# A change to a kernel

A Trainium2 kernel in raw Bass. Each change is traced through the code before it is run; then its result is given, and at the end why.

## The inputs

From the reference program:

~~~python
kernel_name = 'mk_conv_preact_d2_conv_nchw384_34d6cf'
~~~

The reference program's inputs, by name, type and shape:

~~~text
x: float32 [8, 384, 64, 64]
L0_conv_Wq: float32 [384, 384]
L0_conv_bq: float32 [384]
L0_conv_Wk: float32 [384, 384]
L0_conv_bk: float32 [384]
L0_conv_Wv: float32 [384, 384]
L0_conv_bv: float32 [384]
L0_conv_Wfc: float32 [384, 384]
L0_conv_bfc: float32 [384]
L1_conv_fft_filter: float32 [384, 8, 5]
L1_conv_w_in: float32 [384, 384]
L1_conv_w_dw: float32 [384, 1, 3, 3]
L1_conv_w_out: float32 [384, 192]
~~~

## The kernel

This version passes the check below. Parts that the changes do not touch are left out, as marked.

~~~python
import math
import numpy as np
import concourse.bass as bass
from concourse import mybir
from contextlib import ExitStack
B, C, H, W = 8, 384, 64, 64
NTOK = H * W
P = 128
KB = C // P
CHUNK = 512
NCH = NTOK // CHUNK
ROWS = CHUNK // W
TPC = CHUNK // P
NT = NCH * TPC
HEADS, HD = 6, 64
HALF = C // 2
ROT = HALF // 2
GROUP = C // 32
# ... lines 19 to 31 stand in the diff
GBLOCKS = [(k, m) for m in range(KB) for k in range(KB) if abs(k - m) <= 1]
def rotary_tables():
    inv = (np.float32(1.0) / np.float32(THETA) ** (np.arange(0, HALF, 2, dtype=np.float32) / np.float32(HALF))).astype(np.float32)
    part = np.arange(P)
    rows = (np.arange(NT)[None, :] * (P // W) + part[:, None] // W).astype(np.float32)
# ... lines 37 to 46 left out
def patch_basis():
# ... lines 48 to 50 left out
    for u in range(n):
        for v in range(n // 2 + 1):
# ... lines 53 to 62 left out
            for f in (np.cos(ang), np.sin(ang)):
                norm = np.sqrt((f ** 2).sum())
# ... lines 65 to 94 left out
def build_program(nc, x, wqkv_t, bqk, bv, wfc_t, bfc, filt, w_in_t, w_dw, w_out_t,
                  cos_h, sin_h, cs_w, mats, gavg, rowpick, out, images=B):
# ... lines 97 to 99 left out
    x_v = x.rearrange("b (k p) (c n) -> b p k c n", p=P, n=CHUNK)
    out_v = out.rearrange("b (k p) (c n) -> b p k c n", p=P, n=CHUNK)
    x1_dram = nc.dram_tensor("x1_scratch", (images, C, NTOK), fp32, kind="Internal").ap()
    x1_v = x1_dram.rearrange("b (k p) (c n) -> b p k c n", p=P, n=CHUNK)
    ctx = ExitStack()
    with ctx:
        def sb(name, shape, dt=fp32):
            return ctx.enter_context(nc.sbuf_tensor(name, shape, dt))
        def sem(name):
            return ctx.enter_context(nc.semaphore(name))
        t_cosh = sb("t_cosh", [P, NT, ROT])
        t_sinh = sb("t_sinh", [P, NT, ROT])
        t_csw = sb("t_csw", [P, 2, ROT])
        t_mats = sb("t_mats", [P, 5, P])
        ident, headmask, phi, phi_t, sel = (t_mats[:, j, :] for j in range(5))
# ... lines 115 to 126 left out
        wdw = sb("wdw", [P, KB, TAPS])
        wout_hi = sb("wout_hi", [P, 2, C], fp32r)
        wout_lo = sb("wout_lo", [P, 2, C], fp32r)
        g_hi = sb("g_hi", [P, CHUNK], fp32r)
# ... lines 131 to 137 stand in the diff
        dev = sb("dev", [P, 2, KB])
        gmean = sb("gmean", [P, 2, KB])
        gvar = sb("gvar", [P, 2, KB])
        gstd = sb("gstd", [P, 2, KB])
# ... lines 142 to 148 left out
        q_all = big[:, 0:NT * C].rearrange("p (t c) -> p t c", c=C)
# ... lines 150 to 163 left out
        (kvfix, kdiag, kv_t), (qt_lo, ), (xa, ) = overlay(
            [("kvfix", [P, KB, P], fp32), ("kdiag", [P, KB, P], fp32), ("kv_t", [P, KB, P], fp32)],
            [("qt_lo", [P, 2, KB, CHUNK], fp32r)],
            [("xa", [P, 2, KB, CHUNK], fp32)])
# ... lines 168 to 175 left out
        bank = [ctx.enter_context(nc.psum_tensor(f"bank{j}", [P, 512], fp32)) for j in range(8)]
        KVB = 6
        ABANK = ((0, 1, 2), (3, 4, 7))
        DFTB, INVB, OUTB = 2, 3, 4
        ACCB = (6, 7, 5)
# ... lines 181 to 189 left out
        s_xa = [sem(f"s_xa{j}") for j in range(2)]
# ... lines 191 to 217 left out
        s_res = sem("s_res")
# ... lines 219 to 226 left out
        s_img = sem("s_img")
        s_brd = sem("s_brd")
        s_tap = sem("s_tap")
        s_padd = sem("s_padd")
        s_ptap = sem("s_ptap")
        s_dw = sem("s_dw")
        s_gel = sem("s_gel")
        s_gate = sem("s_gate")
        s_rnd = sem("s_rnd")
        s_rest = sem("s_rest")
        s_past = sem("s_past")
        AHEAD = {s_lo: 6, s_xfree: 2, s_rope: 2, s_v: 2, s_kv: 2, s_tp: 6, s_ql: 2, s_qnp: 1, s_res: 6, s_t: 2,
                 s_dft: 2, s_f: 2, s_inv: 2, s_img: 2, s_x1s: 2, s_out: 6, s_elu: 2, s_qn: 1,
                 s_gate: 2, s_gel: 2, s_rest: 2, s_st[0]: 16, s_st[1]: 16}
# ... lines 241 to 243 left out
        def within(edge, a, b, off=0):
            return edge is None or a <= edge + off < b
        def chunk_of(view, i, c):
            return view[ds(i, 1), :, :, ds(c, 1), :].rearrange("b p k c n -> (b p) k (c n)")
        SPLIT = [(0, HALF, HD ** -0.5), (HALF, 2 * HALF, 1.0), (2 * HALF, 3 * HALF, HD ** -0.5),
                 (3 * HALF, 4 * HALF, 1.0), (4 * HALF, 6 * HALF, 1.0)]
        TG = 2
        NCST = 7
        def slot_of(q):
# ... lines 253 to 263 stand in the diff
            def first_load(c):
                sp.dma_start(first_x[:, c], x_v[0, :, :, c, :]).then_inc(s_first[c], 16)
            sp.dma_start(w_raw[:, :, :], wqkv_t.rearrange("(k p) n -> p k n", p=P)).then_inc(s_raw, 16)
            for c in range(3):
                first_load(c)
            sp.wait_ge(s_split, 1)
            sp.dma_start(w_raw[:, 0, C:3 * C], bqk[0:1, :].to_broadcast([P, 2 * C])).then_inc(s_raw, 16)
            sp.dma_start(w_raw[:, :, 0:C], w_in_t.rearrange("(k p) n -> p k n", p=P)).then_inc(s_raw, 16)
            for dst, src in ((t_mats, mats), (t_gavg, gavg), (t_rowpick, rowpick), (bfc_c, bfc), (wdw, w_dw),
                             (wout_raw, w_out_t)):
                sp.dma_start(dst[:], src).then_inc(s_cst, 16)
            sp.wait_ge(s_init, 1)
            sp.dma_start(fsel[0:filt.shape[0], :], filt).then_inc(s_cst, 16)
            for c in range(3, NCH):
                first_load(c)
            for c in range(2):
                sp.dma_start(xa[:, c], x_v[0, :, :, c, :]).then_inc(s_xa[c], 16)
            for dst, src in ((t_csw, cs_w), (t_cosh, cos_h), (t_sinh, sin_h)):
                sp.dma_start(dst[:], src).then_inc(s_tab, 16)
            sp.dma_start(bv_bc[:], bv[0:1, :].to_broadcast([P, C])).then_inc(s_late, 16)
            sp.dma_start(wfc[:], wfc_t.rearrange("(k p) n -> p k n", p=P)).then_inc(s_late, 16)
            def wait(sem, value):
                sp.wait_ge(sem, value)
                sp.sem_inc(s_past, 1)
            for i in range(images):
                def load_next(c, h, par):
                    wait(s_stat, i * 8 + c + (NCH - 1))
                    wait(s_st[par], (i * 8 + 1) * 16)
                    sp.dma_start(xr[:, par], chunk_of(x_v, (i + 1) & (images - 1), c)).then_inc(s_xr[par], 16)
                load_next(0, 0, 0)
                load_next(1, 0, 1)
                def load_a(c, h, edge, par):
                    wait(s_lo, (i * 16 + c) * 3 + 9)
                    sp.dma_start(xa[:, par], chunk_of(x_v, i, c + 2)).then_inc(s_xa[par], 16)
                    load_next(c + 2, h + 1, par)
                steps(NCH - 2, load_a)
                def part_b(c, h, edge, par):
                    if within(edge, 0, NCH, -2):
                        wait(s_res, (i * 16 + c) * 3 + 3)
                        sp.dma_start(chunk_of(x1_v, i, c - 2), xr[:, par]).then_inc(s_st[par], 16)
                    if within(edge, 0, NCH):
                        wait(s_x1s, i * 8 + c + 1)
                        wait(s_st[par], (i * 8 + h + 1) * 16)
                        if edge in (0, 1):
                            wait(s_stat, i * 8 + c + (2 * NCH - 1))
                        sp.dma_start(xr[:, par], chunk_of(x_v, i, c)).then_inc(s_xr[par], 16)
                steps(NCH + 2, part_b)
                wait(s_x1s, i * 8 + (NCH + 2))
                def load_c(c, h, par):
                    wait(s_lo, (i * 16 + c + NCH) * 3 + 3)
                    wait(s_st[par], (i * 8 + h + 2) * 16)
                    sp.dma_start(xa[:, par], chunk_of(x1_v, i, c)).then_inc(s_xa[par], 16)
                for u in range(2):
                    wait(s_out, (i * 16 + (NCH - 1 + u)) * 3 + 6)
                    load_c(u, 0, u)
# ... lines 319 to 327 stand in the diff
                        sp.dma_start(chunk_of(out_v, i, c - 2), xr[:, par]).then_inc(s_st[par], 16)
                    if within(edge, 0, NCH):
                        wait(s_st[par], (i * 8 + h + 5) * 16)
# ... lines 331 to 337 stand in the diff
            nc.gpsimd.memset(fsel[:], 0.0)
            nc.gpsimd.memset(ones_f[:], 1.0)
            nc.gpsimd.memset(vt[:, :, :, P:P + 1], 1.0)
# ... lines 341 to 343 left out
            def low_part(m, k, par, patches=False):
                gp.wait_ge(s_hi, m * 3 + (k + 1))
                dst, src, hi = x_lo[:, par, k], xa[:, par, k], x_hi[:, par, k].bitcast(fp32)
                if patches:
                    dst, hi = (ap.rearrange("p (w r s) -> p w r s", r=ROWS, s=16) for ap in (dst, hi))
                    src = by_patches(src)
                nc.gpsimd.tensor_tensor(dst, src, hi, ALU.subtract).then_inc(s_lo, 1)
# ... lines 351 to 357 left out
            for i in range(images):
                rotated_sum(i * NT, 0)
                def part_a(c, h, edge, par):
                    T = (i * 8 + c) * 4
                    for j in range(TPC):
                        if j < KB and within(edge, 0, NCH, 1):
                            low_part(i * 16 + c + 1, j, 1 - par)
                        if j < TPC - 1 or within(edge, 0, NCH, 1):
# ... lines 366 to 369 left out
                def times_ksum(c, par):
                    n = i * 8 + c
                    gp.wait_ge(s_tp, n * 3 + 3)
                    nc.gpsimd.tensor_tensor(qn[:, par], q_all[:, ds(c * 4, 4), :],
                                            kbc[:, :].unsqueeze(1).to_broadcast([P, TPC, C]), ALU.mult)\
                        .then_inc(s_prod, 1)
                gp.wait_ge(s_tp, i * NCH * 3 + 3)
                nc.gpsimd.tensor_tensor(qn[:, 0, 0:TG], q_all[:, 0:TG, :],
                                        kbc[:, :].unsqueeze(1).to_broadcast([P, TG, C]), ALU.mult).then_inc(s_prod, 1)
                def part_b(c, h, edge, par):
# ... lines 380 to 382 left out
                    nc.gpsimd.tensor_tensor(qn[:, par, 0:TG].rearrange("p t (h d) -> p (t h) d", d=HD),
                                            q_all[:, ds(c * 4, TG), :].rearrange("p t (h d) -> p (t h) d", d=HD),
                                            nrm[:, 0:TG * HEADS].unsqueeze(2).to_broadcast([P, TG * HEADS, HD]), ALU.mult)\
                        .then_inc(s_qnp, 1)
                    if within(edge, 0, NCH, 1):
# ... lines 388 to 397 left out
                def add_product(c, q):
                    n = i * 8 + c
                    gp.wait_ge(s_tap, n * POOL_TAPS + (q + 1))
                    if q > 1:
                        gp.wait_ge(s_padd, n * (POOL_TAPS - 1) + (q - 1))
                    nc.gpsimd.tensor_tensor(prod[:, 0], prod[:, 0], prod[:, slot_of(q)], ALU.add).then_inc(s_padd, 1)
                def part_c(c, h, edge, par):
# ... lines 405 to 411 stand in the diff
        @block.scalar
        def _(act):
            act.wait_ge(s_init, 1)
            def normalise(loads, par):
                act.wait_ge(s_xa[par], loads * 16)
                for k in range(KB):
                    nc.scalar.activation(xa[:, par, k], xa[:, par, k], ACT.Identity, bias=shift[:, 1, k:k + 1],
                                         scale=rstd[:, 1, k:k + 1]).then_inc(s_nrm, 1)
            def high_part(m, par, patches=False):
                act.wait_ge(s_xfree, m + 1)
                for k in range(KB):
                    act.wait_ge(s_nrm, m * 3 + (k + 1))
                    dst, src = x_hi[:, par, k], xa[:, par, k]
                    if patches:
                        dst, src = dst.rearrange("p (w r s) -> p w r s", r=ROWS, s=16), by_patches(src)
                    nc.scalar.activation(dst, src, ACT.Copy).then_inc(s_hi, 1)
# ... lines 428 to 441 left out
            for i in range(images):
                tile_a(i * NT, 0)
                def part_a(c, h, edge, par):
                    T = (i * 8 + c) * 4
                    for j in range(TPC):
                        if j == 0 and within(edge, 0, NCH, 1):
                            high_part(i * 16 + c + 1, 1 - par)
                        if j < TPC - 1 or within(edge, 0, NCH, 1):
# ... lines 450 to 471 left out
                def copy_img(T, c, j):
                    act.wait_ge(s_inv, T + 3)
                    dst = filt_img[:, :, ds(c * ROWS + 1, ROWS), 1 + 16 * j:17 + 16 * j]
                    src = bank[INVB][:, 0:C].rearrange("p (k r s) -> p k r s", k=KB, s=16)
                    nc.scalar.activation(dst, src, ACT.Copy).then_inc(s_img, 1)
                def gelu(c, last):
                    n = i * 8 + c
                    act.wait_ge(s_gate, n * 2 + 2)
                    act.wait_ge(s_dw, dw_count(i, c, (8, 2), last))
                    nc.scalar.activation(gel[HD:P, 1], bank[ACCB[2]][0:HD, :], ACT.Gelu).then_inc(s_gel, 1)
                    act.wait_ge(s_dw, dw_count(i, c, (8, 0), last))
                    nc.scalar.activation(gel[:, 0], bank[ACCB[0]][:, :], ACT.Gelu).then_inc(s_gel, 1)
                def round_gated(c):
# ... lines 485 to 488 left out
                    nc.scalar.activation(g_half[0:HD, :], bank[ACCB[2]][HD:P, :], ACT.Copy).then_inc(s_rnd, 1)
                    act.wait_ge(s_gate, n * 2 + 4)
                    nc.scalar.activation(g_hi[:, :], bank[ACCB[1]][:, :], ACT.Copy).then_inc(s_rnd, 1)
                def product(c, q, first=False):
                    n = i * 8 + c
                    if q == 0:
                        act.wait_ge(s_img, n * 4 + 6)
                        if not first:
                            act.wait_ge(s_dw, dw_count(i, c - 1, (6, 2)))
                    if q != slot_of(q):
                        act.wait_ge(s_padd, n * (POOL_TAPS - 1) + slot_of(q))
                    nc.scalar.activation(prod[:, slot_of(q)].rearrange("p (r s) -> p r s", s=W),
                                         filt_img[:, 2, ds(c * ROWS + q // 3, ROWS), q % 3:q % 3 + W], ACT.Copy,
                                         scale=wdw[:, 2, q:q + 1]).then_inc(s_tap, 1)
# ... lines 503 to 507 left out
                def part_c(c, h, edge, par):
                    T = (i * 8 + c) * 4
                    tile, conv, gated = (within(edge, 0, NCH, -d) for d in range(3))
# ... lines 511 to 515 left out
                    if gated:
# ... lines 517 to 525 left out
                    if gated:
# ... lines 527 to 531 left out
                    if tile:
                        copy_t(T + 3, 1)
                        if within(edge, 0, NCH, 1) and edge != 0:
                            normalise(i * 8 + 5 + h + par, 1 - par)
# ... lines 536 to 542 stand in the diff
                steps(NCH + 2, part_c)
        @block.vector
        def _(dve):
            dve.wait_ge(s_init, 1)
# ... lines 547 to 555 left out
            def split(hi, lo, raw, scale):
                link(nc.vector.tensor_scalar(hi, raw, scale, None, ALU.mult))
                return nc.vector.scalar_tensor_tensor(lo, raw, scale, hi.bitcast(fp32), ALU.mult, ALU.subtract)
# ... lines 559 to 572 left out
            nc.vector.tensor_scalar(wout_lo[HD:P, 1], wout_hi[HD:P, 1].bitcast(fp32), 0.0, None, ALU.mult)
            for a, b, scale in SPLIT[:4]:
# ... lines 575 to 577 left out
                link(nc.vector.tensor_scalar(tmp, tmp, t_rowpick[:, 1:2], None, ALU.mult))
                ins = nc.vector.scalar_tensor_tensor(hi, hi.bitcast(fp32), t_rowpick[:, 0:1], tmp, ALU.mult, ALU.add)
# ... lines 580 to 582 left out
            def group_norm(f):
# ... lines 584 to 598 left out
                nxt(nc.vector.tensor_tensor(newt[:, :, :], dev[:, :, :], dev[:, :, :], ALU.mult), 3)
# ... lines 600 to 604 left out
                nxt(nc.vector.tensor_tensor(newt[:, :, :], rstd[:, :, :], rstd[:, :, :], ALU.mult), 7)
                nxt(nc.vector.tensor_tensor(newt[:, :, :], newt[:, :, :], gvar[:, :, :], ALU.mult), 8)
                nxt(nc.vector.tensor_scalar(newt[:, :, :], newt[:, :, :], -0.5, 1.5, ALU.mult, ALU.add), 9)
                nxt(nc.vector.tensor_tensor(rstd[:, :, :], rstd[:, :, :], newt[:, :, :], ALU.mult), 10)
                nxt(nc.vector.scalar_tensor_tensor(shift[:, :, :], gmean[:, :, :], -1.0, rstd[:, :, :], ALU.mult, ALU.mult), 11)
# ... lines 610 to 617 stand in the diff
                dve.wait_ge(s_xa[par], loads * 16)
                for k in range(KB):
                    nc.vector.tensor_scalar(xa[:, par, k], xa[:, par, k], gmean[:, s, k:k + 1],
                                            rstd[:, s, k:k + 1], ALU.subtract, ALU.mult).then_inc(s_nrm, 1)
            def rope(T, tile, p2):
                wide = [P, 2, ROT, 2]
                dve.wait_ge(s_elu, T + 1)
                tabs = [(t_cosh[:, ds(tile, 1), :].rearrange("p a f -> p (a f)"),
                         t_sinh[:, ds(tile, 1), :].rearrange("p a f -> p (a f)")),
                        (t_csw[:, 0, :], t_csw[:, 1, :])]
                for b in range(2):
                    dve.wait_ge(s_qkv, T * 3 + (b + 1))
                    src = bank[ABANK[p2][b]][:, 0:C].rearrange("p (s f r) -> p s f r", s=2, r=2)
                    for dst, tab in zip((t1, t2), tabs[b]):
                        ins = nc.vector.tensor_tensor(dst[:, p2, b].rearrange("p s (f r) -> p s f r", r=2), src,
                                                      tab.unsqueeze(1).unsqueeze(3).to_broadcast(wide), ALU.mult)
                ins.then_inc(s_rope, 1)
            def elu(T, tile, p2):
# ... lines 636 to 638 left out
                for s, dst in enumerate((qdst, kt[:, p2].rearrange("p (b f) -> p b f", b=2))):
                    ins = nc.vector.scalar_tensor_tensor(dst, t2[:, p2, :, s], 1.0, t1[:, p2, :, s], ALU.min, ALU.add)
# ... lines 641 to 644 left out
            rope(0, 0, 0)
            for i in range(images):
                def part_a(c, h, edge, par):
                    T = (i * 8 + c) * 4
                    if within(edge, 0, NCH, 1):
                        normalise(0, i * 8 + 1 + h + par, 1 - par)
                    for j in range(TPC):
# ... lines 652 to 657 left out
                        if j < TPC - 1 or within(edge, 0, NCH, 1):
                            rope(T + j + 1, c * 4 + (j + 1), (j + 1) % 2)
# ... lines 660 to 662 left out
                dve.wait_ge(s_kv, i * NT + (NT + 2))
# ... lines 664 to 666 left out
                for j in range(KB):
                    ins = nc.vector.tensor_scalar(kdiag[:, j], ident, ksum[:, j:j + 1], None, ALU.mult)
                ins.then_inc(s_kd, 1)
                dve.wait_ge(s_late, 32)
                for j in range(KB):
                    ins = nc.vector.scalar_tensor_tensor(kvfix[:, j], bv_bc[:, j * P:(j + 1) * P], ksum[:, j:j + 1],
                                                         kvp[:, j, 0:P], ALU.mult, ALU.add)
                ins.then_inc(s_kd, 1)
                dve.wait_ge(s_kd, i * 5 + 3)
                nc.vector.tensor_tensor(kvfix[:, :, :], kvfix[:, :, :], headmask.unsqueeze(1).to_broadcast([P, KB, P]),
                                        ALU.mult).then_inc(s_kd, 1)
                def divide_q(c, par):
# ... lines 679 to 689 left out
                    nc.vector.tensor_tensor(by_head[:, TG * HEADS:],
                                            q_all[:, ds(c * 4 + TG, TPC - TG), :].rearrange("p t (h d) -> p (t h) d", d=HD),
                                            nrm[:, TG * HEADS:].unsqueeze(2).to_broadcast([P, (TPC - TG) * HEADS, HD]),
                                            ALU.mult).then_inc(s_qn, 1)
                def low_q(c, par, blocks=range(KB)):
                    for j in blocks:
# ... lines 696 to 706 stand in the diff
                        else:
                            ins = nc.vector.tensor_tensor(xr[:, par, m], ps, xr[:, par, m], ALU.add)
                        ins.then_inc(s_res, 1)
                dve.wait_ge(s_ka, i * 5 + 1)
                dve.wait_ge(s_elu, i * NT + (NT + 2))
                nc.vector.tensor_tensor(qn[:, 0, TG:TPC], q_all[:, TG:TPC, :],
                                        kbc[:, :].unsqueeze(1).to_broadcast([P, TPC - TG, C]), ALU.mult).then_inc(s_kd, 1)
# ... lines 714 to 720 left out
                def part_b(c, h, edge, par):
                    if within(edge, 0, NCH, 1):
                        divide_q(c + 1, 1 - par)
                    if edge == NCH:
                        for m in range(KB):
                            residual(i * 16 + c - 1, i * 12 + 4 + h + par, 1 - par, True, blocks=(m,))
                            dve.wait_ge(s_res, (i * 16 + c) * 3 + (m + 4))
# ... lines 728 to 730 left out
                    if within(edge, 0, NCH, -1):
                        residual(i * 16 + c - 1, i * 12 + 4 + h + par, 1 - par, True)
                    if within(edge, 0, NCH, 1):
                        low_q(c + 1, 1 - par, (0, 1))
                    if within(edge, 0, NCH, -1):
                        dve.wait_ge(s_res, (i * 16 + c) * 3 + 6)
# ... lines 737 to 740 left out
                    if within(edge, 0, NCH, 1):
# ... lines 742 to 744 left out
                def times_filter(T, p2):
                    dve.wait_ge(s_dft, T + 3)
                    dve.wait_ge(s_inv, T + 1)
                    nc.vector.tensor_tensor(gb[:, p2], bank[DFTB][:, 0:C], fsel[:, :], ALU.mult).then_inc(s_f, 1)
                ORDER = [(dy, dx) for dy in (-1, 0, 1) for dx in (-1, 0, 1)]
                def tap(c, q, k, last=False):
                    n = i * 8 + c
                    dy, dx = ORDER[q]
# ... lines 753 to 759 stand in the diff
                            dve.wait_ge(s_padd, (n + 1) * (POOL_TAPS - 1))
                            so_far = prod[:, 0].rearrange("p (r s) -> p r s", s=W)
                    else:
                        dve.wait_ge(s_dw, dw_count(i, c, (q - 1, k), last))
                    nc.vector.scalar_tensor_tensor(dst, src, wdw[:, k, q:q + 1], so_far, ALU.mult, ALU.add)\
                        .then_inc(s_dw, 1)
                def gate_narrow(c, last):
                    n = i * 8 + c
                    dve.wait_ge(s_dw, dw_count(i, c, (8, 2), last))
                    dve.wait_ge(s_gel, n * 2 + 3)
                    b = bank[ACCB[2]][HD:P, :]
# ... lines 771 to 777 stand in the diff
                def rest_narrow(c):
                    dve.wait_ge(s_rnd, (i * 8 + c) * 2 + 1)
                    nc.vector.tensor_tensor(g_half[HD:P, :], bank[ACCB[2]][HD:P, :], g_half[HD:P, :].bitcast(fp32),
                                            ALU.subtract).then_inc(s_rest, 1)
                def rest_wide(c):
                    dve.wait_ge(s_rnd, (i * 8 + c) * 2 + 2)
                    nc.vector.tensor_tensor(g_lo[:, :], bank[ACCB[1]][:, :], g_hi[:, :].bitcast(fp32), ALU.subtract)\
                        .then_inc(s_rest, 1)
                normalise(1, i * 8 + 5, 0)
                for k in range(KB):
                    dve.wait_ge(s_hi, (i * 16 + NCH) * 3 + (k + 1))
                    nc.vector.tensor_tensor(x_lo[:, 0, k].rearrange("p (w r s) -> p w r s", r=ROWS, s=16), by_patches(xa[:, 0, k]),
# ... lines 790 to 792 left out
                dve.wait_ge(s_brd, i + 1)
                def part_c(c, h, edge, par):
                    T = (i * 8 + c) * 4
# ... lines 796 to 825 stand in the diff
                    if tile:
                        times_filter(T + 1, 1)
                    if conv:
                        tap(c - 1, 3, 0)
                    if gated:
                        rest_narrow(c - 2)
                        rest_wide(c - 2)
                    if conv:
                        tap(c - 1, 4, 0)
                    if tile:
                        times_filter(T + 2, 0)
                    if conv:
# ... lines 838 to 857 stand in the diff
            pe.wait_ge(s_init, 1)
            pe.wait_ge(s_cst, NCST * 16)
            nc.tensor.matmul(bank[6][:, 0:C], sel, fsel[:, :], start=True, stop=True).then_inc(s_filter, 1)
            def keep_warm(n, free):
                for _ in range(n):
                    nc.tensor.matmul(bank[free][:, :], win_hi[:, 0, 0:P], w_hi[:, 0, 0:CHUNK], start=True, stop=True)
            def group_avg(f, n_warm=0, free=0):
                for step, (wait, src) in enumerate(((1, lambda k: mv[:, :, k, 0]), (4, lambda k: dev[:, :, k]))):
                    if step == 1:
                        keep_warm(n_warm, free)
                    pe.wait_ge(s_gs, f * 11 + wait)
                    for m in range(KB):
                        ks = [k for k, mm in GBLOCKS if mm == m]
                        for k in ks:
                            ins = nc.tensor.matmul(bank[7][:, 2 * m:2 * m + 2], t_gavg[:, GBLOCKS.index((k, m)), :], src(k),
# ... lines 873 to 876 left out
            def split_product(dst, hi, lo, whi, wlo, m=None, first=True):
                for k in range(KB):
                    if m is not None:
                        pe.wait_ge(s_hi, m * 3 + (k + 1))
                    nc.tensor.matmul(dst, hi(k), whi(k), start=first and k == 0, stop=False)
                    nc.tensor.matmul(dst, hi(k), wlo(k), start=False, stop=False)
                for k in range(KB):
                    if m is not None:
# ... lines 885 to 896 stand in the diff
                        nc.tensor.matmul(dst, ones_r[:, :], qkbias[:, cols], start=True, stop=False)
                    ins = split_product(dst, lambda k: x_hi[:, par, k, tok], lambda k: x_lo[:, par, k, tok],
                                        lambda k: w_hi[:, k, cols], lambda k: w_lo[:, k, cols],
                                        m if j == 0 and b == 0 else None, first=(b == 2))
                    ins.then_inc(s_qkv, 1)
            def add_kv(T, j, first=False, last=False, frees=False):
# ... lines 903 to 905 left out
                for k in range(KB):
                    ins = nc.tensor.matmul(bank[KVB][:, k * (P + 1):(k + 1) * (P + 1)], kt[:, p2, k * P:(k + 1) * P],
                                           vt[:, p2, k, :], start=(first and k == 0), stop=last, skip_group_check=True)
                    if frees and k == 0:
                        ins.then_inc(s_xfree, 1)
                ins.then_inc(s_kv, 1)
# ... lines 912 to 923 stand in the diff
                    if within(edge, 0, NCH, 1):
                        project(T + 4, m + 1, 1 - par, 0)
                    if edge == NCH - 1:
                        keep_warm(4, 5)
                    add_kv(T + 2, 2)
                    if within(edge, 0, NCH, 1):
                        project(T + 5, m + 1, 1 - par, 1)
                    if edge == NCH - 1:
                        keep_warm(6, 5)
                    add_kv(T + 3, 3, last=(edge == NCH - 1))
                steps(NCH, part_a)
                keep_warm(4, 5)
                pe.wait_ge(s_kd, i * 5 + 2)
                nc.tensor.matmul(bank[0][:, 0:C], ones_f[:, :], kdiag[:, :, :], start=True, stop=True).then_inc(s_kp, 1)
                keep_warm(2, 5)
                pe.wait_ge(s_kd, i * 5 + 4)
                for j in range(KB):
                    ins = nc.tensor.transpose(bank[1][:, j * P:(j + 1) * P], kvfix[:, j], ident)
# ... lines 942 to 946 left out
                def transpose_q(c, par, blocks=range(KB)):
# ... lines 948 to 950 left out
                    for j in blocks:
                        pe.wait_ge(s_ql, n * 3 + (j + 1))
                        for u in range(TPC):
                            ins = nc.tensor.transpose(bank[(par + j) % 2][:, u * P:(u + 1) * P],
                                                      qn[:, par, u, j * P:(j + 1) * P], ident)
                        ins.then_inc(s_tp, 1)
                keep_warm(10, 5)
# ... lines 958 to 961 left out
                def part_b(c, h, edge, par):
                    r = (i * 16 + c) * 3
                    for m in range(KB):
                        if m == KB - 1 and within(edge, 0, NCH, 1):
                            transpose_q(c + 1, 1 - par)
                        pe.wait_ge(s_res, r + (m + 1))
                        dst = bank[2 + 3 * par + m][:, :]
                        cols = slice(m * P, (m + 1) * P)
                        for j in range(KB):
                            if m == 0:
                                pe.wait_ge(s_qt, (i * 8 + c) * 3 + (j + 1))
                            nc.tensor.matmul(dst, mout_hi[:, j, cols], qt_hi[:, par, j], start=(j == 0), stop=False)
                            nc.tensor.matmul(dst, mout_lo[:, j, cols], qt_hi[:, par, j], start=False, stop=False)
                        for j in range(KB):
                            if m == 0:
                                pe.wait_ge(s_ql, (i * 8 + c) * 3 + (j + 3))
                            ins = nc.tensor.matmul(dst, mout_hi[:, j, cols], qt_lo[:, par, j], start=False, stop=(j == KB - 1))
                        ins.then_inc(s_out, 1)
                steps(NCH, part_b)
                keep_warm(14, 0)
                group_avg(i + 1, 6, 0)
                keep_warm(10, 0)
                pe.wait_ge(s_split, 3)
                pe.wait_ge(s_res, i * 48 + (3 * NCH + 6))
                def t_tile(T, m, par, j):
                    p2 = j % 2
                    pe.wait_ge(s_t, T + 1)
                    pix = slice(j * P, (j + 1) * P)
                    split_product(bank[p2][:, 0:C], lambda k: x_hi[:, par, k, pix], lambda k: x_lo[:, par, k, pix],
                                  lambda k: win_hi[:, k], lambda k: win_lo[:, k], m if j == 0 else None).then_inc(s_tm, 1)
                def dft_tile(T, j):
                    p2 = j % 2
                    pe.wait_ge(s_t, T + 3)
                    pe.wait_ge(s_f, T + 2)
                    nc.tensor.matmul(bank[DFTB][:, 0:C], phi, tb[:, p2], start=True, stop=True).then_inc(s_dft, 1)
                def inverse_tile(T, j, frees=False):
                    p2 = j % 2
                    pe.wait_ge(s_f, T + 3)
                    pe.wait_ge(s_img, T + 2)
                    for k in range(KB):
                        ins = nc.tensor.matmul(bank[INVB][:, k * P:(k + 1) * P], gb[:, p2, k * P:(k + 1) * P], phi_t,
                                               start=True, stop=True)
# ... lines 1004 to 1013 stand in the diff
                    nc.tensor.matmul(dst, wout_hi[:, 0, cols], g_lo[:, :], start=False, stop=False)
                    nc.tensor.matmul(dst, wout_hi[:, 1, cols], g_half[:, :], start=False, stop=False)
                    nc.tensor.matmul(dst, wout_lo[:, 1, cols], g_half[:, :], start=False, stop=True).then_inc(s_out, 1)
                def taps(c, k, n_taps=PE_TAPS):
                    n = i * 8 + c
                    pe.wait_ge(s_img, n * 4 + 6)
                    if k == 0:
                        pe.wait_ge(s_gel, n * 2 + 2)
# ... lines 1022 to 1028 stand in the diff
                def part_c(c, h, edge, par):
                    T = (i * 8 + c) * 4
                    m = i * 16 + c + NCH
                    tile, prod = within(edge, 0, NCH), within(edge, 0, NCH, -2)
                    conv = within(edge, 0, NCH - 1, -1)
                    last = edge == NCH + 1
                    if edge == NCH:
# ... lines 1036 to 1074 stand in the diff
    import concourse.bacc as bacc
    from concourse.bass_utils import run_bass_kernel_spmd
    a = np.asarray
    images = x.shape[0]
# ... lines 1079 to 1084 left out
    arrays = {
        "x": a(x).reshape(images, C, NTOK),
# ... lines 1087 to 1100 left out
    out = nc.dram_tensor("out", (images, C, NTOK), mybir.dt.float32, kind="ExternalOutput").ap()
    build_program(nc, **aps, out=out, images=images)
    r = run_bass_kernel_spmd(nc, [arrays], core_ids=[0])
    return r.results[0]["out"].reshape(images, C, H, W)
~~~

## The check

Each version is built for the chip and then run in the instruction-level simulator with its race detector on. The run must end, and the outputs must be finite and agree with the reference within bounds. A version can fail by a data race, a semaphore race, a deadlock, NaN or inf, wrong values, a read of memory that it has not written, or a refusal by the build. The simulator fills memory that was never written with NaN and refuses most reads of bytes that still belong to an earlier tile.

## Change 1, to the kernel above

~~~diff
--- before.py
+++ after.py
@@ -19,13 +19,15 @@
 PATCH = 8
 HP, WP = H + 2, W + 2
 TAPS = 9
-PE_TAPS, PE_BLOCKS, PE_LAST = 2, 2, 6
+PE_TAPS, PE_BLOCKS = 2, 2
+PE_LAST = (6, 9)
 POOL_TAPS = 6
 EARLY = [(2, 0), (3, 0), (4, 0), (2, 1), (5, 0), (3, 1), (4, 1), (5, 1)]
 LATE = [(6, 2), (6, 0), (7, 2), (7, 0), (8, 2), (8, 0), (6, 1), (7, 1), (8, 1)]
 NE = len(EARLY)
 ND = NE + len(LATE)
-ND_IMAGE = NCH * ND - NE
+LAST = [(6, 2), (6, 0), (7, 2), (7, 0), (8, 2), (8, 0)]
+ND_IMAGE = (NCH - 1) * ND + len(LAST)
 GN_EPS = 1e-5
 NORM_EPS = 1e-6
 THETA = 10000.0
@@ -131,7 +133,7 @@
         g_lo = sb("g_lo", [P, CHUNK], fp32r)
         g_half = sb("g_half", [P, CHUNK], fp32r)
         fsel = sb("fsel", [P, C])
-        tapdiag = sb("tapdiag", [P, PE_BLOCKS, PE_LAST, P])
+        tapdiag = sb("tapdiag", [P, sum(PE_LAST), P])
         bn_x = sb("bn_x", [P, KB, NCH, 6])
         bn_x1 = sb("bn_x1", [P, KB, NCH, 6])
         mv = sb("mv", [P, 2, KB, 2])
@@ -253,11 +255,12 @@
             return q if q < 4 else q - 3
         def by_patches(ap):
             return ap.rearrange("p (r w s) -> p w r s", r=ROWS, s=16)
-        def out_bank(m, last=False):
-            return (ACCB[2], ACCB[0])[m % 2] if last else OUTB
+        def out_bank(c, m):
+            if c == NCH - 1:
+                return (ACCB[2], ACCB[0])[m % 2]
+            return INVB if c == NCH - 2 and m == 1 else OUTB
         def dw_count(i, c, step, last=False):
-            s = (EARLY + LATE).index(step)
-            return i * ND_IMAGE + c * ND + (s + 1 - (NE if last else 0))
+            return i * ND_IMAGE + c * ND + ((LAST if last else EARLY + LATE).index(step) + 1)
         block = ctx.enter_context(nc.Block())
         @block.sync
         def _(sp):
@@ -319,9 +322,9 @@
                 def part_c(c, h, edge, par):
                     if within(edge, 0, NCH, 2):
                         load_c(c + 2, h + 1, par)
-                    if edge in (NCH - 2, NCH - 1):
+                    if edge in (NCH - 2, NCH - 1) and i + 1 < images:
                         wait(s_lo, (i * 16 + c + (NCH + 2)) * 3 + 3)
-                        sp.dma_start(xa[:, par], chunk_of(x_v, (i + 1) & (images - 1), c - (NCH - 2)))\
+                        sp.dma_start(xa[:, par], chunk_of(x_v, i + 1, c - (NCH - 2)))\
                             .then_inc(s_xa[par], 16)
                     if within(edge, 0, NCH, -2):
                         wait(s_res, (i * 16 + c + NCH) * 3 + 3)
@@ -331,7 +334,7 @@
                         sp.dma_start(xr[:, par], chunk_of(x1_v, i, c)).then_inc(s_xr[par], 16)
                 steps(NCH + 2, part_c)
             for par in range(2):
-                wait(s_xa[par], (images * 8 + 1) * 16)
+                wait(s_xa[par], images * 8 * 16)
                 wait(s_st[par], (images * 8 + 1) * 16)
         @block.gpsimd
         def _(gp):
@@ -405,7 +408,7 @@
                     if within(edge, 0, NCH, -1):
                         for q in range(1, POOL_TAPS):
                             add_product(c - 1, q)
-                    if within(edge, 0, NCH):
+                    if within(edge, 0, NCH if i + 1 < images else NCH - 1):
                         for k in range(KB):
                             low_part(i * 16 + c + (NCH + 1), k, 1 - par, patches=(edge != NCH - 1))
                 steps(NCH + 1, part_c)
@@ -536,7 +539,7 @@
                         copy_img(T + 1, c, 1)
                         if within(edge, 0, NCH, 1) and edge != 0:
                             high_part(i * 16 + c + (NCH + 1), 1 - par, patches=True)
-                        if edge == NCH - 1:
+                        if edge == NCH - 1 and i + 1 < images:
                             high_part(i * 16 + 16, 0)
                         copy_img(T + 2, c, 2)
                         copy_img(T + 3, c, 3)
@@ -610,8 +613,8 @@
             group_norm(0)
             def convolution_constants():
                 for k in range(PE_BLOCKS):
-                    for q in range(PE_LAST):
-                        nc.vector.tensor_scalar(tapdiag[:, k, q], ident, wdw[:, k, q:q + 1], None, ALU.mult)
+                    for q in range(PE_LAST[k]):
+                        nc.vector.tensor_scalar(tapdiag[:, sum(PE_LAST[:k]) + q], ident, wdw[:, k, q:q + 1], None, ALU.mult)
                 dve.wait_ge(s_filter, 1)
                 nc.vector.tensor_copy(fsel[:], bank[6][:, 0:C]).then_inc(s_split, 1)
             def normalise(s, loads, par):
@@ -696,11 +699,11 @@
                         dve.wait_ge(s_qt, (i * 8 + c) * 3 + (j + 1))
                         nc.vector.tensor_tensor(qt_lo[:, par, j], bank[(par + j) % 2][:, :], qt_hi[:, par, j].bitcast(fp32),
                                                 ALU.subtract).then_inc(s_ql, 1)
-                def residual(r, loads, par, bias, last=False, blocks=(0, 1, 2)):
+                def residual(r, loads, par, bias, blocks=(0, 1, 2)):
                     dve.wait_ge(s_xr[par], loads * 16)
                     for m in blocks:
                         dve.wait_ge(s_out, r * 3 + (m + 7))
-                        ps = bank[2 + 3 * par + m if bias else out_bank(m, last)][:, :]
+                        ps = bank[2 + 3 * par + m if bias else out_bank(r - i * 16 - NCH, m)][:, :]
                         if bias:
                             ins = nc.vector.scalar_tensor_tensor(xr[:, par, m], ps, bfc_c[:, m:m + 1], xr[:, par, m],
                                                                  ALU.add, ALU.add)
@@ -753,7 +756,7 @@
                     src = filt_img[:, k, ds(c * ROWS + (1 + dy), ROWS), 1 + dx:1 + dx + W]
                     dst = bank[ACCB[k]][:, :].rearrange("p (r s) -> p r s", s=W)
                     so_far = dst
-                    if q == (PE_TAPS, PE_TAPS, POOL_TAPS)[k] or (last and q == PE_LAST):
+                    if q == (PE_TAPS, PE_TAPS, POOL_TAPS)[k] or (last and q == 6):
                         if k < PE_BLOCKS:
                             dve.wait_ge(s_ptap, n * PE_BLOCKS + (k + 1))
                         else:
@@ -771,7 +774,10 @@
                     nc.vector.tensor_tensor(b, gel[HD:P, 1], b, ALU.mult).then_inc(s_gate, 1)
                 def gate_wide(c, last):
                     n = i * 8 + c
-                    dve.wait_ge(s_dw, dw_count(i, c, (8, 1), last))
+                    if last:
+                        dve.wait_ge(s_ptap, (n + 1) * PE_BLOCKS)
+                    else:
+                        dve.wait_ge(s_dw, dw_count(i, c, (8, 1)))
                     dve.wait_ge(s_gel, n * 2 + 4)
                     b = bank[ACCB[1]][:, :]
                     nc.vector.tensor_tensor(b, gel[:, 0], b, ALU.mult).then_inc(s_gate, 1)
@@ -796,30 +802,43 @@
                     tile, gated = within(edge, 0, NCH), within(edge, 0, NCH, -2)
                     conv = within(edge, 0, NCH - 1, -1)
                     last = edge == NCH + 1
-                    def add_out(d, m, final=False):
+                    def add_out(d, m):
                         residual(i * 16 + c + (NCH - d), i * 12 + (8 if d == 2 else 7) + h + (0 if d == 2 else par),
-                                 (par + d) % 2, False, final, (m,))
+                                 (par + d) % 2, False, (m,))
+                    if last:
+                        for q, k in LAST:
+                            tap(c - 2, q, k, last)
+                        for m in range(KB):
+                            add_out(3, m)
+                        gate_narrow(c - 2, last)
+                        if i + 1 < images:
+                            rope((i + 1) * NT, 0, 0)
+                        rest_narrow(c - 2)
+                        gate_wide(c - 2, last)
+                        rest_wide(c - 2)
+                        for m in range(KB):
+                            add_out(2, m)
+                        return
                     if gated:
-                        if not last:
-                            dve.wait_ge(s_img, T + 2)
-                        tap(c - 2, 6, 2, last)
-                        tap(c - 2, 6, 0, last)
-                        tap(c - 2, 7, 2, last)
-                    if within(edge, 0, NCH, -3):
+                        dve.wait_ge(s_img, T + 2)
+                        tap(c - 2, 6, 2)
+                        tap(c - 2, 6, 0)
+                        tap(c - 2, 7, 2)
+                    if 3 <= c <= NCH:
                         add_out(3, 2)
                     if gated:
-                        tap(c - 2, 7, 0, last)
-                        tap(c - 2, 8, 2, last)
-                        tap(c - 2, 8, 0, last)
-                        tap(c - 2, 6, 1, last)
+                        tap(c - 2, 7, 0)
+                        tap(c - 2, 8, 2)
+                        tap(c - 2, 8, 0)
+                        tap(c - 2, 6, 1)
                     if tile:
                         times_filter(T, 0)
                     if gated:
-                        tap(c - 2, 7, 1, last)
+                        tap(c - 2, 7, 1)
                         gate_narrow(c - 2, last)
-                        tap(c - 2, 8, 1, last)
+                        tap(c - 2, 8, 1)
                         gate_wide(c - 2, last)
-                    if edge == NCH - 1:
+                    if edge == NCH - 1 and i + 1 < images:
                         normalise(0, i * 8 + 9, 0)
                     if conv:
                         tap(c - 1, 2, 0)
@@ -838,20 +857,16 @@
                         tap(c - 1, 2, 1)
                         tap(c - 1, 5, 0)
                         tap(c - 1, 3, 1)
-                    if last:
-                        rope((i + 1) * NT, 0, 0)
-                    if gated:
-                        add_out(2, 0, last)
+                    if 2 <= c < NCH:
+                        add_out(2, 0)
                     if tile:
                         times_filter(T + 3, 1)
                     if conv:
                         tap(c - 1, 4, 1)
-                    if gated:
-                        add_out(2, 1, last)
+                    if 2 <= c < NCH:
+                        add_out(2, 1)
                     if conv:
                         tap(c - 1, 5, 1)
-                    if last:
-                        add_out(2, 2, last)
                 steps(NCH + 2, part_c)
         @block.tensor
         def _(pe):
@@ -885,12 +900,12 @@
                         pe.wait_ge(s_lo, m * 3 + (k + 7))
                     ins = nc.tensor.matmul(dst, lo(k), whi(k), start=False, stop=(k == KB - 1))
                 return ins
-            def project(T, m, par, j):
+            def project(T, m, par, j, blocks=range(3)):
                 p2 = j % 2
                 pe.wait_ge(s_rope, T + 1)
                 pe.wait_ge(s_v, T + 1)
                 tok = slice(j * P, (j + 1) * P)
-                for b in range(3):
+                for b in blocks:
                     dst = bank[ABANK[p2][b]][:, 0:C]
                     cols = slice(b * C, (b + 1) * C)
                     if b < 2:
@@ -912,12 +927,13 @@
             for j in range(2):
                 project(j, 0, 0, j)
             for i in range(images):
-                pe.wait_ge(s_res, i * 48 + 6)
                 def part_a(c, h, edge, par):
                     T = (i * 8 + c) * 4
                     first = edge == 0
                     m = i * 16 + c
                     project(T + 2, m, par, 2)
+                    if first:
+                        pe.wait_ge(s_res, i * 48 + 6)
                     add_kv(T, 0, first=first)
                     project(T + 3, m, par, 3)
                     add_kv(T + 1, 1, frees=True)
@@ -1004,10 +1020,10 @@
                         if frees and k == 0:
                             ins.then_inc(s_xfree, 1)
                     ins.then_inc(s_inv, 1)
-                def out_block(c, m, last=False):
+                def out_block(c, m):
                     pe.wait_ge(s_rest, (i * 8 + c) * 2 + 4)
-                    pe.wait_ge(s_res, (i * 16 + c + NCH) * 3 + (m + (5 if last else 6)))
-                    dst = bank[out_bank(m, last)][:, :]
+                    pe.wait_ge(s_res, (i * 16 + c + NCH) * 3 + (m + 6 if c < NCH - 2 else 5 + max(m, 1)))
+                    dst = bank[out_bank(c, m)][:, :]
                     cols = slice(m * P, (m + 1) * P)
                     nc.tensor.matmul(dst, wout_hi[:, 0, cols], g_hi[:, :], start=True, stop=False)
                     nc.tensor.matmul(dst, wout_lo[:, 0, cols], g_hi[:, :], start=False, stop=False)
@@ -1022,7 +1038,7 @@
                     else:
                         pe.wait_ge(s_rest, n * 2 + 2)
                     for q in range(n_taps):
-                        ins = nc.tensor.matmul(bank[ACCB[k]][:, :], tapdiag[:, k, q],
+                        ins = nc.tensor.matmul(bank[ACCB[k]][:, :], tapdiag[:, sum(PE_LAST[:k]) + q],
                                                filt_img[:, k, ds(c * ROWS + q // 3, ROWS), q % 3:q % 3 + W],
                                                start=(q == 0), stop=(q == n_taps - 1))
                     ins.then_inc(s_ptap, 1)
@@ -1036,39 +1052,44 @@
                         pe.wait_ge(s_img, (i + 1) * NT + 2)
                         pe.wait_ge(s_f, (i + 1) * NT + 2)
                         pe.wait_ge(s_t, (i + 1) * NT + 2)
-                        project((i + 1) * NT, (i + 1) * 16, 0, 0)
-                        taps(c - 1, 0, PE_LAST)
-                        taps(c - 1, 1, PE_LAST)
-                    if tile:
-                        t_tile(T, m, par, 0)
-                        t_tile(T + 1, m, par, 1)
-                        dft_tile(T, 0)
-                        t_tile(T + 2, m, par, 2)
+                        if i + 1 < images:
+                            project((i + 1) * NT, (i + 1) * 16, 0, 0)
+                        taps(c - 1, 0, PE_LAST[0])
+                        for b in range(KB):
+                            out_block(c - 2, b)
+                        taps(c - 1, 1, PE_LAST[1])
+                    if last:
+                        pe.wait_ge(s_res, (i * 16 + c + NCH - 2) * 3 + 6)
+                        if i + 1 < images:
+                            project((i + 1) * NT + 1, (i + 1) * 16, 0, 1, (0, 1))
+                        for b in range(KB):
+                            out_block(c - 2, b)
+                        if i + 1 < images:
+                            project((i + 1) * NT + 1, (i + 1) * 16, 0, 1, (2,))
+                    if not tile:
+                        return
+                    t_tile(T, m, par, 0)
+                    t_tile(T + 1, m, par, 1)
+                    dft_tile(T, 0)
+                    t_tile(T + 2, m, par, 2)
                     if conv:
                         taps(c - 1, 0)
-                    if tile:
-                        dft_tile(T + 1, 1)
-                        inverse_tile(T, 0)
-                        t_tile(T + 3, m, par, 3)
-                        dft_tile(T + 2, 2)
-                        inverse_tile(T + 1, 1, frees=True)
+                    dft_tile(T + 1, 1)
+                    inverse_tile(T, 0)
+                    t_tile(T + 3, m, par, 3)
+                    dft_tile(T + 2, 2)
+                    inverse_tile(T + 1, 1, frees=True)
                     if conv:
                         taps(c - 1, 1)
-                    if last:
-                        keep_warm(30, 3)
                     if prod:
-                        out_block(c - 2, 0, last)
-                    if tile:
-                        dft_tile(T + 3, 3)
-                        inverse_tile(T + 2, 2)
+                        out_block(c - 2, 0)
+                    dft_tile(T + 3, 3)
+                    inverse_tile(T + 2, 2)
                     if prod:
-                        out_block(c - 2, 1, last)
-                    if tile:
-                        inverse_tile(T + 3, 3)
+                        out_block(c - 2, 1)
+                    inverse_tile(T + 3, 3)
                     if prod:
-                        out_block(c - 2, 2, last)
-                    if last:
-                        project((i + 1) * NT + 1, (i + 1) * 16, 0, 1)
+                        out_block(c - 2, 2)
                 steps(NCH + 2, part_c)
 def kernel(x, L0_conv_Wq, L0_conv_bq, L0_conv_Wk, L0_conv_bk, L0_conv_Wv, L0_conv_bv, L0_conv_Wfc, L0_conv_bfc,
            L1_conv_fft_filter, L1_conv_w_in, L1_conv_w_dw, L1_conv_w_out):
~~~

### Trace

1. Hunks in order.
- Constants: `PE_LAST = (6, 9)`, a `LAST` list of six taps, `ND_IMAGE = 7*17+6 = 125`.
- `tapdiag` goes from 12 to 15 P-wide blocks, 1536 bytes more per partition.
- `out_bank(c, m)` picks 5/6/5 for tile 7, 4/3/4 for tile 6, 4 otherwise. `dw_count` indexes `LAST` for the last tile.
- SP: the next-image `xa` loads only if `i + 1 < images`; the final `s_xa` wait is `images*8*16`.
- Pool and Act: next-image `low_part` and `high_part` are guarded.
- Vector: `tapdiag` is filled flat, `residual` takes its bank from r, `gate_wide` waits on `s_ptap` when last, part_c has a separate `last` body.
- PE: `project` takes blocks, the `s_res` wait moves after `project(T+2)`, `out_block` waits change, the tail of part_c is rewritten and `keep_warm(30, 3)` goes.

2. Is c a Python number, since `3 <= c <= NCH` and `out_bank` compare it? The body of `steps` is left out. `images` is a Python loop, the old `edge == NCH - 1` tests use numbers, and the parts receive c and edge together. Nothing printed makes c a register. With edge = c, h = c//2, par = c%2, the load counts below come out exact, which fits an unrolled loop.

3. `s_dw` count. Tiles 0 to 6 give 8 early and 9 late each. At edge 8 `conv` is 8-1 < 7, false, so tile 7 has no early taps; at edge 9 it has six. The sum is 119+6 = 125, which equals `ND_IMAGE`. Act's `gelu` waits for (8,2) at 119+5 and (8,0) at 119+6. Inside the chain, (7,2) waits for index 0, count 1, and (7,0) for count 2. The first `product` of tile 7 waits for (6,2) of tile 6 by the ordinary list. The counts agree.

4. Tap coverage of tile 7. Block 0: PE does q 0..5, Vector 6, 7, 8. Block 1: PE does 0..8. Block 2: six pool taps, then Vector 6, 7, 8. All nine appear once per block. `tapdiag` slots are 0..5 for k=0 and 6..14 for k=1, written by `range(PE_LAST[k])`, and ordinary tiles use 6+q for q<2. For q=8 the rows are 56+2..65 of 66, in bounds. The new matmul operands are SBUF fp32 into a 512-column bank, legal.

5. Who holds off tap (6,0)? `q == 6` makes Vector wait `s_ptap >= n*2+1`, incremented by `taps(7, 0)` at PE edge 8. For (6,2), q equals `POOL_TAPS`, so it waits `s_padd`. The missing `s_img` wait is covered: PE `taps` waits `s_img n*4+6`, Act's product does too.

6. PE edge 8 by hand. It waits all images copied and filtered, projects into banks 0,1,2, then `taps(7,0)` into bank 6 after `s_gel >= 7*2+2 = 16`, meaning both gelus of tile 6 given the 2 ahead. Then `out_block(6, b)`: `s_rest >= 6*2+4 = 16`, tile 6 rests done at Vector edge 8. `s_res` base is 14*3 (i=0): b=0 and b=1 need base+6, meaning tile 5 entirely finished, so bank 4 is free; bank 3 was freed by `s_img`. b=2 needs base+7, meaning tile 6 block 0 added, so bank 4 is free again.

7. Can that b=2 wait deadlock? Block 0 of tile 6 is added in Vector's edge 9 body, after the six `LAST` taps. Those need `taps(7,0)`, already issued before, and the pool sums, which come from Act's products at its edge 8. Tile 5 block 2 is added at Vector edge 8 by `3 <= 8 <= NCH`. No step there needs `taps(7,1)`, which PE issues after the out blocks. The chain moves on.

8. Vector edge 9 onward: `add_out(3,m)` is tile 6, xr parity 0, loads 7+4+1 = 12; `add_out(2,m)` is tile 7, parity 1, loads 8+4 = 12. `residual` gets r-i*16-8 = 6 and 7, matching PE's `out_bank`. `gate_narrow` needs gelu count n*2+3; `rope` needs the projection from edge 8; `rest_narrow` needs the first rounding, which in Act comes before the wait for `s_gate n*2+4`. `gate_wide` waits `s_ptap (n+1)*2`, both tile 7 groups, then gelu n*2+4. `rest_wide` follows. None waits on PE's edge 9 work.

9. PE edge 9: `s_res >= (i*16+15)*3+6` is all of tile 6, so banks 3 and 4 are free before `project(..., (0, 1))`. `out_block(7,b)` waits `s_rest 7*2+4`, all rests; bank 5 was last read by `rest_narrow`, bank 6 by the wide gelu. b=2 waits base+7 for bank 5. Block 2 of `project` goes into bank 7 only after those, so after `rest_wide`. Bank conflicts by the Trainium skill's PSUM page are per bank and quadrant; each reuse here has a completed count before it.

10. The moved wait: `project(T+2)` writes banks 0,1,2, untouched by tile 7 residuals, and waits `s_rope T+3`. `add_kv` into bank 6 comes after `s_res i*48+6`, the previous image complete. Bank 6 was read by tile 7 block 1, covered.

11. Are `g_hi`, `g_half`, `g_lo` overwritten while PE reads them for tile 6? Part of `round_gated` is left out, but `gate_narrow(7)` follows `add_out(3,2)`, which waits tile 6's last `s_out`; Act rounds after that gate. Ordered.

12. The earlier `rope`. It now writes t1/t2 before `gate_wide` reads `gel[:, 0]` and while `taps(7,1)` may still read `filt_img`. Are t1/t2 overlaid with either? Their declarations are left out, so no fault can be shown; this stays open. `q_all`, which shares `big` with other data, is written by Vector's elu after `gate_wide` has waited on `s_ptap`, so that reuse is ordered.

13. Last-image guards. Per parity, `xa` loads per image are 1+3+4 = 8, so `images*8*16` is exact. Vector's `normalise(0, i*8+9, 0)`, Act's `high_part`, Pool's edge-7 `low_part`, both PE projections and `rope` are all guarded alike; no waiter is left without its producer. `s_past` is incremented by fewer SP waits in the last image; no printed line waits on it. The final `s_st` counts are unchanged: 4+4 stores per image, plus the one ahead.

14. SP edge 8 waits tile 6's residual, now in Vector edge 9, whose xr data was loaded at SP edge 6. Nothing in edge 9 needs a later SP load, so there is no cycle. Space grows 1.5 KiB; the total cannot be formed.

15. Weighing: counts, banks and guards all close. The riskiest new access is PE's `project` into banks 3, 4 and 7 beside the late out blocks, closed by the `s_res` wait and by `s_rest` in `out_block`. Residual doubt lies in the unseen overlays around `rope` and in SBUF space. The forecast is a pass.

Verdict before the run: it passes the check (chance of passing: 80 in 100).

### Result

The version failed with a data race.

~~~text
RaceCondition: Single-core race (core 0)
WRITE(bank5) without proper synchronization with prior op READ(bank5) which is DVE instruction #672, but this WRITE is only synchronized with DVE instructions through #671.
Prior Instruction I-11834 : DVE TensorTensor wait:S[s_rnd]>=13 out=[dt.float32r@g_half_set+32768:[[512, 64], [1, 512]]] in=[dt.float32@bank5_set+32768:[[512, 64], [1, 512]], dt.float32@g_half_set+32768:[[512, 64], [1, 512]]] op=AluOpType.subtract  update:S[s_rest]++1
Current Instruction I-11838 : DVE TensorScalarPtr wait:S[s_padd]>=40 out=[dt.float32@bank5_set:[[512, 128], [1, 512]]] in=[dt.float32@big_set+12540:[[13068, 128], [66, 8], [1, 64]], dt.float32@wdw_set+24:[[27, 128], [1, 1]], dt.float32@prod_set:[[2048, 128], [1, 512]]] op0=AluOpType.mult reverse0=False op1=AluOpType.add reverse1=False apply_transpose=False is_tensor_scalar_addr=False is_scalar_tensor_tensor=True is_tensor_tensor_scan=False negate_second_output=False  update:S[s_dw]++1
~~~

## Trying a fix

Prior DVE #672 reads bank5 and waits `s_rnd` >= 13 = 6*2+1: `rest_narrow(6)` of image 0, at edge 8. The current write, with `s_padd` >= 40 = (7+1)*5, is `tap(7, 6, 2)`, first of `LAST` at edge 9. Only `rest_wide(6)` is issued between them, and program order does not order the accesses. The old edge 8 called `add_out(2, 0)`, whose `s_out` wait followed PE's `s_rest` wait in `out_block`. `if 2 <= c < NCH:` drops that call at c = 8 and the `last` body adds tile 6 only after the taps. Tap (6, 0) still gets its bank 6 order through `s_ptap`. A repair can wait for the rests before the first tap: two ahead plus 14 gives 16 = 7*2+2. Waiting at the head of the loop keeps the deferred additions.

~~~diff
--- before.py
+++ after.py
@@ -807,4 +807,5 @@
                                  (par + d) % 2, False, (m,))
                     if last:
+                        dve.wait_ge(s_rest, (i * 8 + c - 2) * 2 + 2)
                         for q, k in LAST:
                             tap(c - 2, q, k, last)
~~~

At c = 9 the wait asks for i*16+16, reached when both rests of tile 6 complete. Both are issued earlier on Vector and depend on nothing at edge 9, so no deadlock follows. Their completion orders the bank 5 read before the tap, and no space or other count changes. The remaining risk is a later fault that this one hid, chiefly `rope` moved ahead of `gate_wide` with the declarations of `t1` and `t2` left out, or the next image's projections. A pass is the likelier outcome. Chance of passing: 80 in 100.

The patched version passed the check.

The run confirms that ordering the bank 5 read before the `LAST` taps is enough for this check; the patched version was not run on a chip. The patch cures the fault. It asks for slightly more than needed: 15 covers `rest_narrow(6)`, and 16 also holds the first tap for `rest_wide(6)`, an overlap given up. The deferred additions stay. By the code, the same line with 15, or a wait for 15 in the first-tap branch of `tap`, should also do.

## Why change 1 failed

The rule comes from the message: the checker wants a completed count between these two accesses even within one engine, here Vector. Before the change, the `s_out` waits of edge 8's additions supplied it. On a chip this is likely harmless (not run): the Trainium skill calls Vector's queue strict FIFO, and a full-width op stands between. Its measured same-engine hazard is read-after-write, which one intervening Vector op removes; this one is a write after a read.

The trace in hindsight. Step 5 fell short. It asked who holds off tap (6,0) and passed (6,2) with "q equals `POOL_TAPS`, so it waits `s_padd`". That wait is there, but it orders the data read from `prod`; the last reader of the destination, bank 5, was never sought. Step 9 then said "each reuse here has a completed count before it" without visiting the reuse of bank 5 by the first tap. Step 15 carried the gap into its weighing: "counts, banks and guards all close" is false for bank 5.

Step 7 even placed block 0 of tile 6 "after the six `LAST` taps", but used it only for deadlock. Listing the waits removed with `add_out(2, 0, last)` and `add_out(2, 1, last)` at edge 8, then asking which other Vector wait covers the narrow rest, would have shown the gap. The patched version supplies that wait.

Step 8 ends with "None waits on PE's edge 9 work". Over all that the step lists this is false: `add_out(2, m)` waits for the `s_out` count of `out_block(7, m)`, which PE issues at edge 9. No deadlock follows, because those blocks need only the rests and additions that Vector issues earlier.

Step 2 leaned towards an unrolled loop with edge = c; the failure does not depend on it.

To carry over. When a change moves or skips a consumer on an engine, list the waits it carried and check which later instruction of that engine relied on them, above all a write that reuses a PSUM bank the same engine has just read. A wait for the new data, where its producer runs on another engine than the old reader, does not cover that reader unless the producer was itself ordered after it.
